# Decoder layer: quantised attention, quantised gated layers, top-two routed expert feed-forward

A Trainium2 kernel in raw Bass, and a series of changes to it. Each change is traced through the code, then its result is given.

The kernel runs one decoder layer over 2048 tokens on five hand-written engine queues inside one `nc.Block()`. Attention, a pair of quantised layers and a routed feed-forward with 1024 expert slots follow one another in five large SBUF slabs, which are viewed anew in each phase, and in the eight banks of `PS`. Named semaphores order the queues against each other, and `Own` makes a queue wait for its own instruction. In the last phase `slab[2]` first holds the raw first weight as `WRAW1`, which the scalar queue squares for a norm and the tensor queue transposes in 16 groups. Its lower half then becomes `XG`, which is filled with zeros, gathered by slot index, passed through both feed-forward products and scattered back to `out`.

## The inputs

The reference program's inputs, by name, type and shape:

~~~text
x: float32 [4, 512, 512]
fside_BxS2xS2_0: float32 [4, 512, 512]
ctx_1024: float32 [4, 512, 256]
L0_attn_q_weight: float32 [512, 512]
L0_attn_k_weight: float32 [512, 512]
L0_attn_v_weight: float32 [512, 512]
L0_attn_o_weight: float32 [512, 512]
L0_attn_q_bias: float32 [512]
L0_attn_k_bias: float32 [512]
L0_attn_v_bias: float32 [512]
L0_attn_o_bias: float32 [512]
L0_ffn_router_w: float32 [8, 512]
L0_ffn_w1: float32 [2048, 512]
L0_ffn_b1: float32 [2048]
L0_ffn_w2: float32 [512, 2048]
L0_ffn_b2: float32 [512]
~~~

## The kernel

This version passes the check below. Parts that the changes do not touch are left out, as marked.

~~~python
from contextlib import ExitStack
import concourse.bass as bass
from concourse import mybir
F32, BF16, F16, U32 = mybir.dt.float32, mybir.dt.bfloat16, mybir.dt.float16, mybir.dt.uint32
ALU, ACT, AX = mybir.AluOpType, mybir.ActivationFunctionType, mybir.AxisListType
RMAX = bass.bass_isa.ReduceOp.max
P = 128
B, S, D = 4, 512, 512
T = B * S
NT = T // P
CT = D // P
HEADS, DH = 32, 16
CHUNK = 64
NC = T // CHUNK
GH = 4
NG = HEADS // GH
NI = B * NG
KB = S // P
QMAX = 7.0
ROUND = 12582912.0
TWO_ONES = 1.0 + 0x3F80 / 2.0 ** 23
LN_EPS = 1e-5
W_TOP, H_TOP = 2.0 ** 14, 2.0 ** 15
X_NORM = 23.0
HALVES = ((0, 0), (0, 1), (1, 0))
E, CAP, FF = 8, 128, 2048
SLOTS = E * CAP
ST = SLOTS // P
FT = FF // P
FFH = D // 2
EPS = 1e-6
Q8 = 127.0
RING = 4
MROW = 96
Q_PARTS = (0, 0, 0, 1, 1, 2)
K_PARTS = (0, 1, 2, 0, 1, 0)
class Own:
    def __init__(self, eng, sem):
        self.eng, self.sem, self.n = eng, sem, 0
    def __call__(self, ins):
        self.n += 1
        ins.then_inc(self.sem, 1)
        self.eng.wait_ge(self.sem, self.n)
def decoder_kernel(nc, x, fside, ctxw, wq, wk, wv, wo, bq, bk, bv, bo, router, w1, b1, w2, b2, out):
    ctx = ExitStack()
    with ctx:
        def sb(name, shape, dt=F32):
            return ctx.enter_context(nc.sbuf_tensor(name, shape, dt))
        def sem(name):
            return ctx.enter_context(nc.semaphore(name))
        def dram(name, shape, dt=F32):
            return nc.dram_tensor(name, shape, dt, kind="Internal").ap()
        slab = [sb(f"slab{i}", [P, 8192]) for i in range(5)]
        X = slab[0][:, :].rearrange("p (t d) -> p t d", d=D)
        HT = slab[1][:, :].rearrange("p (b c t) -> p b c t", b=B, c=CT)
        QT = slab[2][:, 0:4096].bitcast(BF16).rearrange("p (b c t) -> p b c t", b=B, c=CT)
        QTF = slab[2][:, 0:4096].bitcast(BF16)
        XF = [slab[2][:, 4096:6144], slab[2][:, 6144:8192], slab[1][:, 6144:8192]]
        SPLIT = slab[1][:, 0:6144].bitcast(BF16).rearrange("p (r s t) -> p r s t", r=2, s=3)
        WT3 = slab[3][:, 0:6144].rearrange("p (m i o) -> p m i o", m=3, i=CT)
        WR = slab[4][:, 0:4096].rearrange("p (r o d) -> p r o d", r=2, o=CT)
        WI = slab[4][:, 4096:6144].bitcast(BF16).rearrange("p (r o d) -> p r o d", r=2, o=CT)
        WTMP = slab[4][:, 6144:8192].rearrange("p (o d) -> p o d", o=CT)
        V = slab[4][:, :].rearrange("p (b g k c) -> p b g k c", b=B, g=NG, k=KB)
        CBB = slab[3][:, :].rearrange("p (t d) -> p t d", d=D)
        QP = slab[2][:, 0:4096].bitcast(BF16).rearrange("p (r h q) -> p r h q", r=RING, h=GH)
        KP = slab[2][:, 4096:8192].bitcast(BF16).rearrange("p (r h q) -> p r h q", r=RING, h=GH)
        PROB = slab[3][:, :].rearrange("p (k h q) -> p k h q", k=KB, h=GH)
        CTX = slab[1][:, :].rearrange("p (g q) -> p g q", q=S)
        H2 = slab[1][:, :].rearrange("p (t d) -> p t d", d=D)
        DIN = (D, FFH)
        def tiles(n, lo, width, dt=F32):
            a = slab[n][:, lo:lo + (width * 4 if dt == F32 else width * 2)]
            a = a if dt == F32 else a.bitcast(dt)
            return a.rearrange("p (t d) -> p t d", t=4)
        def turned(n, lo, w):
            return slab[n][:, lo:lo + w * 2].bitcast(BF16).rearrange("p (i t) -> p i t", i=w // P)
        LSTEPS = 2 * B
        def chain(n):
            return n % 2
        def layer(n):
            return (n // 2) % 2
        def batch(n):
            return 2 * (n % 2) + n // 4
        def width(n):
            return DIN[layer(n)]
        OWN_SLAB = (2, 4)
        LW = [[tiles(3, 4096 * c + 2048 * a, DIN[a]) for a in range(2)] for c in range(2)]
        LA = [tiles(3, 4096 * c + 3072, FFH) for c in range(2)]
        LXQ = [[tiles(m, 0, w, BF16) for w in DIN] for m in OWN_SLAB]
        LWQ = [[tiles(m, 1024, w, BF16) for w in DIN] for m in OWN_SLAB]
        LXT = [[turned(m, 2048, w) for w in DIN] for m in OWN_SLAB]
        LWT = [[turned(m, 3072, w) for w in DIN] for m in OWN_SLAB]
        LXM = [slab[m][:, 2048:2560] for m in OWN_SLAB]
        LH = [tiles(m, 4096, D) for m in OWN_SLAB]
        DIAG = [slab[m][:, 6144:7680].rearrange("p (a d) -> p a d", a=3) for m in OWN_SLAB]
        ROWW = [slab[m][:, 7680:8192] for m in OWN_SLAB]
        def xin(n):
            return H2[:, 4 * batch(n):4 * batch(n) + 4] if layer(n) == 0 else LA[chain(n)]
        WRAW1 = slab[2][:, :].rearrange("p (j d) -> p j d", d=D)
        WRAW2 = slab[1][:, :].rearrange("p (o f) -> p o f", o=CT)
        def halves(ap, n):
            return ap.bitcast(F16).rearrange("p (s n f) -> p s n f", s=2, n=n)
        W1T, W2T = halves(slab[3][:, :], CT), halves(slab[4][:, :], FT)
        XG = slab[2][:, 0:4096].rearrange("p (t d) -> p t d", d=D)
        XGT = halves(slab[2][:, 4096:8192], CT)
        HID = [halves(slab[n][:, :], FT) for n in range(2)]
        SPREAD = slab[4][:, 0:DH * P]
        DENS, RECIP = slab[4][:, 2048:2560], slab[4][:, 2560:3072]
        EARLY = NI - RING
        ROWS_A = (B - 1) * NG * GH
        WB = sb("WB", [P, 4, CT, D], BF16)
        WOT = sb("WOT", [P, CT, D])
        HB = sb("HB", [P, 4, D])
        SWV, SWO = sb("SWV", [P, D]), sb("SWO", [P, D])
        identf, ones = sb("identf", [P, P]), sb("ones", [P, P])
        identb = sb("identb", [P, P], BF16)
        LWM = [HB[:, 0], HB[:, 1]]
        CXS = HB[:, 0:2]
        VST = HB[:, 2:4].rearrange("p r (k h c) -> p r k h c", k=KB, h=GH)
# ... lines 121 to 129 left out
        AQ, BQ = sb("AQ", [P, 2, CT, NC]), sb("BQ", [P, 2, CT, NC])
        NM = SWV[:, 144:144 + 16 * RING].rearrange("p (r n) -> p r n", r=RING)
        MS = SWV[:, 128:144].bitcast(BF16)
        MT = SWV[0:32, 0:128].bitcast(BF16).rearrange("p (a q) -> p a q", a=2)
# ... lines 134 to 154 left out
        RWT = route(CT, 32)
        LG, PR = route(NT, E), route(NT, E)
        mxl = route(NT)
        TOP, IDX = route(NT, E), route(NT, E, dt=U32)
        idxf = route(2, NT)
        iota8 = route(E, dt=F32)
        OH = route(2 * NT, E)
        OHB = route(2 * NT, E, dt=BF16)
        CUMA, CUMB, TOT = route(2 * NT, E), route(2 * NT, E), route(2 * NT, E)
# ... lines 164 to 168 left out
        META = route(NT, 4)
        SMETA = route(ST, 4)
        sid = route(ST, dt=U32)
        RWRAW = route(D)
        LGT = route(S)
# ... lines 174 to 181 left out
        WBANK = (0, 1, 6, 7)
        b2row = WOT[:, 0]
        YR = WOT[:, 1:3]
        PS = ctx.enter_context(nc.psum_tensor("PS", [P, 8, 512], F32))
        WTRB = PS[:, 4:6, :].rearrange("p a b -> p (a b)").bitcast(BF16).rearrange("p (i o) -> p i o", i=CT)
        QKS = [dram(f"{n}_split", [3, NI, GH * DH, S], BF16) for n in "qk"]
        CVD = [dram(f"chunk_bias_rows{n}", [NC, D]) for n in range(2)]
        METAD = dram("slot_tokens", [SLOTS, 4])
        CBT = small["mn"][:, :].rearrange("p (c n) -> p c n", c=CT)
        DEN = dram("denominators", [NI * GH, S])
        BCN = B * CT * (S // CHUNK)
        def bc(ap):
            return ap.unsqueeze(2).broadcast_to([P, ap.shape[1], CHUNK])
        def by_chain(ap):
            return ap.rearrange("p (a b t) -> p a b t", a=2, b=2)
        def by_chunk(ap):
            return ap.rearrange("p (n k) -> p n k", k=CHUNK)
        def over_channels(ap):
            return ap[:, :].rearrange("p (b c n) -> p c b n", b=B, c=CT)
        Q_DVE, Q_ACT = 100, 28
        def quantised(lo, hi):
            a = slab[1][:, CHUNK * lo:CHUNK * hi]
            return a, by_chunk(a)
# ... lines 205 to 238 left out
        l_wmax, l_mm, l_h, l_silu, l_diagw = sem("l_wmax"), sem("l_mm"), sem("l_h"), sem("l_silu"), sem("l_diagw")
        x2_done, x2_out, w1_in, w2_in, b12_in, rw_in, meta_init = (
            sem(n) for n in ("x2_done", "x2_out", "w1_in", "w2_in", "b12_in", "rw_in", "meta_init"))
        lgt_ready, logit_tr, wt_tr, wt_out, rwt_ready, logit_mm, lg_ready, lg_exp = (
            sem(n) for n in ("lgt_ready", "logit_tr", "wt_tr", "wt_out", "rwt_ready", "logit_mm", "lg_ready", "lg_exp"))
        oh_ready, cum_ready, any_ready, rank_ready, dest_ready, meta_out, meta_in = (
            sem(n) for n in ("oh_ready", "cum_ready", "any_ready", "rank_ready", "dest_ready", "meta_out", "meta_in"))
        sid_ready, xg_zero = sem("sid_ready"), sem("xg_zero")
        xg_in = [sem(f"xg_in{t}") for t in range(ST)]
        sq_ready, b1_ready, f_top, f_scales, wt_lo, x_lo, gelu_done, hid_lo = (
            sem(n) for n in ("sq_ready", "b1_ready", "f_top", "f_scales", "wt_lo", "x_lo", "gelu_done", "hid_lo"))
        f1_mm, gelu_out, f2_mm, y_ready, y_out = (sem(n) for n in ("f1_mm", "gelu_out", "f2_mm", "y_ready", "y_out"))
        def steps(eng, body):
            for i in range(RING):
                body(i, i)
            with eng.Fori(1, NI // RING - 1) as n:
                for r in range(RING):
                    body(n * RING + r, r)
            for i in range(NI - RING, NI):
                body(i, i % RING)
        ORDER = [(0, 0), (1, 0), (0, 1), (1, 1), (2, 0), (2, 1), (3, 0), (3, 1)]
        DONE = {k: ORDER.index((k, 1)) for k in range(KB)}
        FIRST, TURNED = 12, 8
        TURN = [("S", 1 + (n + FIRST) // 16, (n + FIRST) % 16) for n in range(16)]
        TURN.insert(TURNED, ("M", 1, 0))
        LEAD = [(2 * s + (2 * s >= TURNED), 2 * s + 2 + (2 * s + 2 >= TURNED)) for s in range(8)]
        SBANK = (0, 1, 7)
        def previous(n):
            n -= {0: 2, 1: 2, 2: 5}.get(n, 3)
            return n % len(TURN), n // len(TURN)
        NORM_BANKS = 3 * SBANK + (2, 3, 4, 5) + SBANK
        SPREADS = {1: 1, 2: 1, 3: 1, 5: 1, 6: 1, 7: 1}
        def norm_banks(k):
            return 4 if k < 3 else 2
        def v_bank(t):
            return 4 * (1 - t // 2 % 2) + t % 2
        def exists(j):
            return not isinstance(j, int) or 0 <= j < NI
        def turns(i, lo=0, hi=len(TURN)):
            for n in range(lo, hi):
                kind, ahead, m = TURN[n]
                if exists(i + ahead):
                    yield kind, i + ahead, m, n
        def wait(eng, semaphore, value):
            if not isinstance(value, int) or value > 0:
                eng.wait_ge(semaphore, value)
        block = ctx.enter_context(nc.Block())
        @block.sync
        def _(sp):
            weights = (wq, wk, wv, wo)
            def load_w(m):
                if m >= 2:
                    sp.dma_start(WR[:, m % 2], weights[m].rearrange("(o p) d -> p o d", p=P)).then_inc(w_in[m], 16)
                    return
                for g in range(2):
                    for h in range(GH):
                        sp.dma_start(WR[64 * g + h:64 * g + 64:GH, m % 2],
                                     weights[m].rearrange("(o g h j) d -> g h j o d", g=2, h=GH, j=DH)[g, h]
                                     ).then_inc(w_in[m], 16)
            def load_x(b):
                sp.dma_start(X[:, 4 * b:4 * b + 4], x[b].rearrange("(t p) d -> p t d", p=P)).then_inc(x_in[b], 16)
# ... lines 300 to 342 left out
            def send_maxima(j, r):
                wait(sp, mt_copied, j + 1)
                sp.dma_start(QP[MROW:MROW + 2, r % RING].rearrange("a h (t q) -> a (h t) q", t=4),
                             MT[:, r % 2]).then_inc(mrow_in[r % 2], 16)
            def send_context(i, r):
                sp.wait_ge(cx_copied, i + 1)
                g = (i - r % 2) // 2 if isinstance(i, int) else (i - r % 2) * S
                for h in range(GH):
                    p0 = 64 * (r % 2) + DH * h
                    dst = CTX[p0:p0 + DH, g] if isinstance(i, int) else slab[1][p0:p0 + DH, bass.ds((i - r % 2) * (S // 2), S)]
                    sp.dma_start(dst, CXS[32 * h:32 * h + DH, r % 2]).then_inc(cx_out[r % 2], 16)
                sp.dma_start(DEN[bass.ds(i * GH, GH)], CXS[DH:P:32, r % 2]).then_inc(cx_out[r % 2], 16)
# ... lines 355 to 383 left out
            sp.dma_start(RWRAW[0:E], router).then_inc(rw_in, 16)
            sp.dma_start(b1col[:, :], b1.rearrange("(j p) -> p j", p=P), allow_slow_non_contiguous=True).then_inc(b12_in, 16)
            sp.dma_start(b2row, b2.unsqueeze(0).broadcast_to([P, D])).then_inc(b12_in, 16)
            sp.wait_ge(x2_done, 3)
# ... lines 388 to 399 left out
        def _(pool):
# ... lines 401 to 404 left out
            own(nc.gpsimd.memset(half[:, :], -0.5))
            nc.gpsimd.memset(ones[:, :], 1.0).then_inc(consts, 1)
            own(nc.gpsimd.memset(rnd[:, 0:1], ROUND))
            nc.gpsimd.memset(rnd[:, 1:2], -ROUND).then_inc(consts, 1)
            def inv_std(lo, hi, k):
                pool.wait_ge(ve_ready, k)
                r, v, h = (by_chain(a[:, :])[:, :, lo:hi] for a in (rstd, ve, half))
                nc.gpsimd.tensor_tensor(r, v, h, ALU.pow).then_inc(rstd_ready, 1)
            def quantise(k):
                pool.wait_ge(tm_ready, k)
                nc.gpsimd.partition_all_reduce(tmaxb[:, :], tm[:, :], P, RMAX).then_inc(tmax_ready, 1)
            inv_std(0, 2, 1)
            for k, v in enumerate((bq, bk)):
                for g in range(2):
                    for h in range(GH):
                        pool.dma_start(bcol[64 * g + h:64 * g + 64:GH, k],
                                       v.rearrange("(o g h j) -> g h j o", g=2, h=GH, j=DH)[g, h],
                                       allow_slow_non_contiguous=True).then_inc(bcol_in, 16)
            quantise(1)
            def third(k):
                pool.wait_ge(qk_m, k + 1)
                nc.gpsimd.tensor_tensor(SPLIT[:, k % 2, 2], XF[k % 3], SPLIT[:, k % 2, 1],
                                        ALU.subtract).then_inc(qk_l, 1)
            pool.wait_ge(cbb_in, 32)
            for t in range(NT):
                if t % 2 == 0 and t:
                    third(t // 2 - 1)
                pool.wait_ge(v_scaled, t + 1)
                nc.gpsimd.tensor_tensor(V[:, t // KB, :, t % KB], HB[:, t % 4].rearrange("p (g c) -> p g c", g=NG),
                                        CBB[:, t].rearrange("p (g c) -> p g c", g=NG), ALU.add).then_inc(v_added, 1)
            third(7)
            pool.wait_ge(v_added, NT)
            own(nc.gpsimd.memset(VST[:, :, :, :, DH:32], 1.0))
            def body(i, r):
                wait(pool, pv_done, KB * (i - 1))
                src = slab[4][:, bass.ds(i * (KB * 64), KB * 64)].rearrange("p (k h j) -> p k h j", k=KB, h=GH)
                for k in range(KB):
# ... lines 442 to 448 left out
            quantise(2)
            pool.wait_ge(cbb_in, 64)
            for t in range(NT):
                pool.wait_ge(o_scaled, t + 1)
                nc.gpsimd.tensor_tensor(HB[:, t % 4], HB[:, t % 4], CBB[:, t], ALU.add).then_inc(o_added, 1)
            inv_std(0, 1, 2)
            own(nc.gpsimd.memset(ls[:, :], 0.5))
            def root(n):
                w = width(n) // P
                pool.wait_ge(l_ratio, n + 1)
                nc.gpsimd.tensor_tensor(lsi[:, 0:w], lr[:, 0:w], ls[:, 0:w], ALU.pow).then_inc(l_root, 1)
            def weight_diagonal(n):
                c = chain(n)
                pool.wait_ge(l_scale, n + 1)
                nc.gpsimd.tensor_tensor(DIAG[c][:, 2].rearrange("p (o q) -> p o q", q=P),
                                        identf[:, :].unsqueeze(1).broadcast_to([P, CT, P]),
                                        lsc[c][:, 1].unsqueeze(2).broadcast_to([P, CT, P]), ALU.mult).then_inc(l_diagw, 1)
# ... lines 466 to 475 left out
                                        pattern=[[1, P]], channel_multiplier=-1))
            own(nc.gpsimd.memset(onesb[:, :], 1.0))
            own(nc.gpsimd.iota(sid, pattern=[[0, ST]], base=T, channel_multiplier=0))
            own(nc.gpsimd.tensor_copy(SMETA[:, :, 0], sid))
            nc.gpsimd.memset(SMETA[:, :, 1:4], 0.0).then_inc(sid_ready, 1)
            own(nc.gpsimd.iota(dest, pattern=[[P, NT]], base=0, channel_multiplier=1))
            own(nc.gpsimd.tensor_copy(META[:, :, 0], dest))
            own(nc.gpsimd.iota(dest[:, 0:E], pattern=[[1, E]], base=0, channel_multiplier=0))
            nc.gpsimd.tensor_copy(iota8, dest[:, 0:E]).then_inc(sid_ready, 1)
            def largest(k, lo, hi):
                own(nc.gpsimd.partition_all_reduce(ftop[:, lo:hi], fsum[:, lo:hi], P, RMAX))
                own(nc.gpsimd.tensor_scalar(froot[:, k:k + 1], ftop[:, lo:lo + 1], 1e-30, None, ALU.max))
                nc.gpsimd.tensor_tensor(froot[:, k:k + 1], froot[:, k:k + 1], half[:, 0:1], ALU.pow).then_inc(f_top, 1)
            pool.wait_ge(sq_ready, 1)
            pool.wait_ge(b1_ready, 1)
            largest(0, 0, 2)
            pool.wait_ge(dest_ready, 1)
            pool.wait_ge(meta_init, 16)
            for t in range(NT):
                nc.gpsimd.indirect_dma_start(METAD, bass.IndirectOffsetOnAxis(dest[:, t:t + 1], 0), META[:, t], None,
                                             bounds_check=SLOTS - 1, oob_is_err=False).then_inc(meta_out, 16)
                if t == NT // 2:
                    pool.wait_ge(sq_ready, 2)
                    largest(1, 2, 3)
            pool.wait_ge(wt_tr, 16)
            nc.gpsimd.memset(XG, 0.0).then_inc(xg_zero, 1)
            pool.wait_ge(xg_zero, 1)
            pool.wait_ge(sid_ready, 3)
            pool.wait_ge(x2_out, 16 * B)
            rows = out.rearrange("b s d -> (b s) d")
            for t in range(ST):
                nc.gpsimd.indirect_dma_start(XG[:, t], None, rows, bass.IndirectOffsetOnAxis(sid[:, t:t + 1], 0),
                                             bounds_check=T - 1, oob_is_err=False).then_inc(xg_in[t], 16)
            for t in range(ST):
                pool.wait_ge(y_ready, t + 1)
                nc.gpsimd.indirect_dma_start(rows, bass.IndirectOffsetOnAxis(sid[:, t:t + 1], 0), XG[:, t], None,
                                             bounds_check=T - 1, oob_is_err=False).then_inc(y_out, 16)
        @block.vector
        def _(dve):
# ... lines 515 to 517 left out
            def weight(m):
                dve.wait_ge(w_in[m], 16 if m >= 2 else 128)
                own(nc.vector.tensor_reduce(wamax[:, :], WR[:, m % 2], AX.X, ALU.max, apply_absolute_value=True))
                own(nc.vector.tensor_scalar(sw[:, m], wamax[:, :], 1.0 / QMAX, 1e-9, ALU.mult, ALU.max))
                nc.vector.reciprocal(swi[:, m], sw[:, m]).then_inc(sw_ready, 1)
            def statistics(lo, hi):
                for t in range(lo, hi):
                    ins = nc.vector.bn_stats(stats[:, t], X[:, t])
                own(ins)
            def moments(lo, hi):
                for t in range(NT):
                    if lo <= t // KB % 2 < hi:
                        ins = nc.vector.bn_aggr(mv[:, t], stats[:, t])
                own(ins)
                nc.vector.tensor_scalar(by_chain(ve[:, :])[:, :, lo:hi], by_chain(mv[:, :, 1])[:, :, lo:hi], LN_EPS, None,
                                        ALU.add).then_inc(ve_ready, 1)
            def norm(k):
                if k == 1:
                    for b in range(B):
                        dve.wait_ge(x_in[b], 16)
                        statistics(KB * b, KB * b + KB)
                    moments(0, 2)
                dve.wait_ge(rstd_ready, (1, 5)[k - 1])
                for t in range(NT):
                    if t >= 4:
                        dve.wait_ge(rows_tr, NT * (k - 1) + t - 3)
                    nc.vector.tensor_scalar(HB[:, t % 4], X[:, t], mv[:, t, 0:1], rstd[:, t:t + 1],
                                            ALU.subtract, ALU.mult).then_inc(rows_ready, 1)
            def extremes(b):
                lo, hi = b * BCN // B, (b + 1) * BCN // B
                _, v = quantised(lo, hi)
                nc.vector.tensor_reduce(small["mx"][:, lo:hi], v, AX.X, ALU.max)
                own(nc.vector.tensor_reduce(small["mn"][:, lo:hi], v, AX.X, ALU.min))
            def quantise(k):
# ... lines 552 to 558 left out
                nc.vector.tensor_reduce(tm[:, :].rearrange("p (b n) -> p b n", b=B),
                                        s["cmax"][:, :].rearrange("p (b c n) -> p b n c", b=B, c=CT), AX.X,
                                        ALU.max).then_inc(tm_ready, 1)
                nc.vector.tensor_copy(flat["mn"].rearrange("p (c b n) -> p c b n", b=B, c=CT),
                                      over_channels(s["cbias"])).then_inc(cbt_ready, 1)
                own(nc.vector.memset(flat["pw"], 2.0 ** -7))
                dve.wait_ge(tmax_ready, k)
                def each_tile(ap):
                    return ap[:, :].rearrange("p (b n) -> p b n", b=B).unsqueeze(2).broadcast_to([P, B, CT, NC // B])
                def four(ap):
                    return ap[:, :].rearrange("p (b c n) -> p b c n", b=B, c=CT)
                own(nc.vector.tensor_copy(four(s["mx"]), each_tile(tmaxb)))
                def passes(j, dst):
                    return nc.vector.scalar_tensor_tensor(flat[dst], flat["cmax"], 2.0 ** (7 - j), flat["mx"],
                                                          ALU.mult, ALU.is_gt)
# ... lines 574 to 588 left out
                if k == 2:
                    dve.wait_ge(cb_ready, 4)
                    dve.wait_ge(bo_in, 16)
                    nc.vector.tensor_tensor(cbrow[:, :], PS[0:NC, 7, :], cbrow[:, :], ALU.add).then_inc(cbrow_ready, 1)
                part, v = quantised(0, Q_DVE)
                own(nc.vector.tensor_tensor(v, v, bc(s["cbias"][:, 0:Q_DVE]), ALU.subtract))
# ... lines 595 to 633 left out
            def rest(k):
                dve.wait_ge(qk_h, k + 1)
                nc.vector.tensor_tensor(XF[k % 3], XF[k % 3], SPLIT[:, k % 2, 0], ALU.subtract).then_inc(qk_r, 1)
            def v_rows(t):
                dve.wait_ge(v_mm, t + 1)
                if t >= 4:
                    dve.wait_ge(v_added, t - 3)
                nc.vector.scalar_tensor_tensor(HB[:, t % 4], PS[:, v_bank(t)], s0col[:, t:t + 1], SWV[:, :],
                                               ALU.mult, ALU.mult).then_inc(v_scaled, 1)
# ... lines 643 to 695 left out
            def residual(t):
                dve.wait_ge(o_added, t + 1)
                nc.vector.tensor_tensor(X[:, t], X[:, t], HB[:, t % 4], ALU.add).then_inc(x1_done, 1)
# ... lines 699 to 712 left out
            def second_norm(n):
                dve.wait_ge(rstd_ready, 2 + n // 4)
                for t in range(4 * batch(n), 4 * batch(n) + 4):
                    ins = nc.vector.tensor_scalar(H2[:, t], X[:, t], mv[:, t, 0:1], rstd[:, t:t + 1], ALU.subtract,
                                                  ALU.mult)
                own(ins)
            def weight_maxima(n):
                dve.wait_ge(lw_in[n % 4], 16 * (n // 4 + 1))
                nc.vector.tensor_reduce(LWM[chain(n)][:, 0:width(n)],
                                        LW[chain(n)][layer(n)].rearrange("p t d -> p d t"), AX.X, ALU.max,
                                        apply_absolute_value=True).then_inc(l_wmax, 1)
# ... lines 724 to 739 left out
            def scales(n):
                c, w, xi, wi = chain(n), width(n), xin(n), LW[chain(n)][layer(n)]
                ic = w // P
                nc.vector.tensor_reduce(LXM[c][:, 0:w], xi.rearrange("p t d -> p d t"), AX.X, ALU.max,
                                        apply_absolute_value=True).then_inc(l_max, 1)
                dve.wait_ge(l_maxt, n + 1)
                own(nc.vector.tensor_reduce(lmax[:, :, 0:ic], PS[:, 4 * c:4 * c + 2, 0:w].rearrange(
# ... lines 747 to 763 left out
            def steps_of_rounding(n):
# ... lines 765 to 768 left out
                own(nc.vector.tensor_scalar(lsc[c], lmax, EPS, 1.0 / Q8, ALU.max, ALU.mult))
                nc.vector.reciprocal(lin[c], lsc[c]).then_inc(l_scale, 1)
                dve.wait_ge(l_scale, n + 1)
                for t in range(4):
                    ins = nc.vector.tensor_scalar(xi[:, t], xi[:, t], lin[c][:, 0, t:t + 1], ROUND, ALU.mult, ALU.add)
                own(ins)
                nc.vector.tensor_scalar(LXQ[c][layer(n)], xi, ROUND, None, ALU.subtract).then_inc(l_xq, 1)
            def product(n):
                c = chain(n)
                dve.wait_ge(l_out, 3 * n + 3)
                for t in range(4):
                    dve.wait_ge(l_mm, 4 * n + t + 1)
                    nc.vector.scalar_tensor_tensor(LH[c][:, t], PS[:, 4 * c + (2, 3, 0, 1)[t]], lsc[c][:, 0, t:t + 1],
                                                   ROWW[c], ALU.mult, ALU.mult).then_inc(l_h, 1)
# ... lines 783 to 807 left out
            dve.wait_ge(b12_in, 32)
            nc.vector.tensor_reduce(fsum[:, 1:2], b1col[:, :], AX.X, ALU.max, apply_absolute_value=True).then_inc(b1_ready, 1)
            own(nc.vector.memset(RWT, 0.0))
            dve.wait_ge(rwt_ready, 1)
# ... lines 812 to 817 left out
            own(nc.vector.tensor_reduce(mxl, LG, AX.X, ALU.max))
            nc.vector.tensor_tensor(LG, LG, mxl.unsqueeze(2).broadcast_to([P, NT, E]), ALU.subtract).then_inc(lg_ready, 1)
            dve.wait_ge(lg_exp, 1)
            own(nc.vector.tensor_reduce(mxl, PR, AX.X, ALU.add))
            own(nc.vector.reciprocal(wgt, mxl))
# ... lines 823 to 834 left out
            nc.vector.tensor_copy(OHB, OH).then_inc(oh_ready, 1)
            def prefix(total, a, b, count):
                src, step = total, 1
                while step < count:
                    dst = a if src is not a else b
                    own(nc.vector.tensor_copy(dst[:, 0:step], src[:, 0:step]))
                    own(nc.vector.tensor_tensor(dst[:, step:count], src[:, step:count], src[:, 0:count - step], ALU.add))
                    src, step = dst, 2 * step
                return src
            dve.wait_ge(f_top, 1)
            own(nc.vector.tensor_scalar(fw[:, 0:1], froot[:, 0:1], W_TOP, None, ALU.mult))
            own(nc.vector.reciprocal(fbound[:, 0:1], froot[:, 0:1]))
            own(nc.vector.tensor_scalar(fback1, fbound[:, 0:1], 1.0 / W_TOP, None, ALU.mult))
            own(nc.vector.scalar_tensor_tensor(fbound[:, 1:2], fbound[:, 0:1], X_NORM, ftop[:, 1:2], ALU.mult, ALU.add))
            own(nc.vector.reciprocal(fhid, fbound[:, 1:2]))
            nc.vector.tensor_scalar(fhid, fhid, H_TOP, None, ALU.mult).then_inc(f_scales, 1)
            dve.wait_ge(cum_ready, 2)
            own(nc.vector.tensor_copy(TOT, PS[:, 3, 0:2 * NT * E].rearrange("p (t e) -> p t e", e=E)))
            at_end = prefix(TOT, CUMA, CUMB, 2 * NT)
            own(nc.vector.tensor_tensor(TOT, at_end, TOT, ALU.subtract))
            own(nc.vector.tensor_tensor(CUMB, PS[:, 2, 0:2 * NT * E].rearrange("p (t e) -> p t e", e=E), TOT, ALU.add))
            own(nc.vector.tensor_tensor(CUMA, CUMB, OH, ALU.mult))
            own(nc.vector.tensor_reduce(cnt, CUMA, AX.X, ALU.add))
            own(nc.vector.tensor_scalar(keep, cnt, float(CAP), None, ALU.is_le))
            own(nc.vector.tensor_tensor(anyk, keep[:, 0:NT], keep[:, NT:2 * NT], ALU.max))
            nc.vector.tensor_copy(anyb, anyk).then_inc(any_ready, 1)
            own(nc.vector.tensor_tensor(cnt[:, 0:NT], keep[:, 0:NT], TOP[:, :, 0], ALU.mult))
            own(nc.vector.tensor_tensor(cnt[:, NT:2 * NT], keep[:, NT:2 * NT], TOP[:, :, 1], ALU.mult))
# ... lines 863 to 870 left out
            own(nc.vector.scalar_tensor_tensor(mxl, mxl, -1.0 - 2 * SLOTS, anyk, ALU.add, ALU.mult))
            nc.vector.tensor_scalar(dest, mxl, float(2 * SLOTS), None, ALU.add).then_inc(dest_ready, 1)
            def low(n):
                part = W1T[:, :, :, P * n:P * n + P] if n < FT else W2T[:, :, n - FT]
                ps = PS[:, WBANK[n % 4]]
                ps = ps.rearrange("p (c q) -> p c q", c=CT) if n < FT else ps
                dve.wait_ge(wt_out, n + 1)
                nc.vector.scalar_tensor_tensor(part[:, 1], ps, fw[:, n // FT:n // FT + 1], part[:, 0], ALU.mult,
                                               ALU.subtract).then_inc(wt_lo, 1)
            dve.wait_ge(f_scales, 1)
            for n in range(FT):
                low(n)
            dve.wait_ge(f_top, 2)
            own(nc.vector.tensor_scalar(fw[:, 1:2], froot[:, 1:2], W_TOP, None, ALU.mult))
            own(nc.vector.reciprocal(fback2, froot[:, 1:2]))
            nc.vector.scalar_tensor_tensor(fback2, fback2, 1.0 / (W_TOP * H_TOP), fbound[:, 1:2], ALU.mult,
                                           ALU.mult).then_inc(f_scales, 1)
            for n in range(FT, 2 * FT):
                if n == 2 * FT - 3:
                    dve.wait_ge(meta_in, 16)
                    nc.vector.tensor_copy(sid, SMETA[:, :, 0]).then_inc(sid_ready, 1)
                low(n)
            dve.wait_ge(f_scales, 2)
            def low_rows(t):
                dve.wait_ge(rows_out, 2 * NT + t + 1)
                nc.vector.tensor_tensor(XGT[:, 1, :, P * t:P * t + P], PS[:, 6 + t % 2].rearrange("p (c q) -> p c q", c=CT),
                                        XGT[:, 0, :, P * t:P * t + P], ALU.subtract).then_inc(x_lo, 1)
            for t in range(ST):
                dve.wait_ge(xg_in[t], 16)
# ... lines 900 to 905 left out
            for n in range(2 * FT):
                h, j = n // FT, n % FT
                dve.wait_ge(gelu_out, n + 1)
                nc.vector.scalar_tensor_tensor(HID[h][:, 1, j], HB[:, n % 4], fhid, HID[h][:, 0, j], ALU.mult,
                                               ALU.subtract).then_inc(hid_lo, 1)
            for t in range(ST):
                dve.wait_ge(f2_mm, t + 1)
                own(nc.vector.scalar_tensor_tensor(YR[:, t % 2], PS[:, 4 + t % 2], fback2, b2row, ALU.mult, ALU.add))
                nc.vector.scalar_tensor_tensor(XG[:, t], YR[:, t % 2], SMETA[:, t, 1:2], XG[:, t], ALU.mult,
                                               ALU.add).then_inc(y_ready, 1)
        @block.tensor
        def _(pe):
# ... lines 918 to 931 left out
            def norm(k, count=NT, first=0):
                for t in range(first, count):
                    n = NT * (k - 1) + t
                    pe.wait_ge(rows_ready, n + 1)
                    banks = norm_banks(k)
                    if t >= banks:
                        pe.wait_ge(rows_out, n - banks + 1)
                        if k == 3:
                            pe.wait_ge(x_lo, t - 1)
                    for c in range(CT):
                        ins = nc.tensor.transpose(PS[:, 8 - banks + t % banks, P * c:P * c + P], HB[:, t % 4, P * c:P * c + P], identf[:, :])
                    ins.then_inc(rows_tr, 1)
# ... lines 944 to 953 left out
            for n in range(2):
                nc.tensor.matmul(PS[:, 3 + n, :], ones[:, :], HB[:, 2 * n], start=True, stop=True).then_inc(swrow_ready, 1)
            pe.wait_ge(cbt_ready, 1)
            for m in range(2):
# ... lines 958 to 985 left out
            pe.wait_ge(at_ready, 1)
            def ahead(i, r, lo, hi):
                for kind, j, m, n in turns(i, lo, hi):
                    was, item = previous(n)
# ... lines 990 to 1038 left out
            def spread(lo, hi):
                for n in range(lo, hi):
# ... lines 1041 to 1051 left out
                    nc.tensor.matmul(PS[:, NORM_BANKS[n]], SPREAD[0:rows, P * n:P * n + P], RECIP[0:rows],
                                     start=True, stop=True).then_inc(rb_mm, 1)
            ahead(-2, -2, 0, len(TURN))
            ahead(-1, -1, 0, len(TURN))
# ... lines 1056 to 1086 left out
            def spread_roots(n):
                c, w = chain(n), width(n)
                pe.wait_ge(l_diag, n + 1)
                for a in range(2):
                    nc.tensor.matmul(PS[:, 4 * c + 2 + a, 0:w], ones[:, :], DIAG[c][:, a, 0:w], start=True,
                                     stop=True).then_inc(l_row, 1)
            def turn(n, k):
                c = chain(n)
# ... lines 1095 to 1105 left out
            for n in range(LSTEPS):
                c, ic, more = chain(n), width(n) // P, n + 1 < LSTEPS
                pe.wait_ge(l_diagw, n + 1)
                nc.tensor.matmul(PS[:, 4 * c, :], ones[:, :], DIAG[c][:, 2], start=True, stop=True).then_inc(l_rowt, 1)
                if more:
                    turn_maxima(n + 1)
# ... lines 1112 to 1136 left out
                ins = nc.tensor.transpose(PS[:, 0, P * q:P * q + P], LGT[:, P * q:P * q + P], identf[:, :])
            ins.then_inc(logit_tr, 1)
            pe.wait_ge(oh_ready, 1)
            for a, m in enumerate((tri, onesb)):
                nc.tensor.matmul(PS[:, 2 + a, 0:2 * NT * E], m[:, :], OHB.rearrange("p t e -> p (t e)"), start=True,
                                 stop=True).then_inc(cum_ready, 1)
            pe.wait_ge(any_ready, 1)
            for a, m in enumerate((tri, onesb)):
                nc.tensor.matmul(PS[:, 4 + a, 0:NT], m[:, :], anyb, start=True, stop=True).then_inc(rank_ready, 1)
            for n in range(2 * FT):
                if n % FT == 0:
                    pe.wait_ge((w1_in, w2_in)[n // FT], 16)
                if n >= 4:
                    pe.wait_ge(wt_lo, n - 3)
                for i in range(CT):
                    raw = WRAW1[:, n, P * i:P * i + P] if n < FT else WRAW2[:, i, P * (n - FT):P * (n - FT) + P]
                    ins = nc.tensor.transpose(PS[:, WBANK[n % 4], P * i:P * i + P], raw, identf[:, :])
                ins.then_inc(wt_tr, 1)
            pe.wait_ge(wt_lo, 2 * FT)
            norm(3, ST // 2)
            pe.wait_ge(x_lo, ST // 2)
            for n in range(2 * FT):
                h, j = n // FT, n % FT
                if n == 3:
                    norm(3, ST, ST // 2)
                if n == FT:
                    pe.wait_ge(x_lo, ST)
                if n >= 4:
                    pe.wait_ge(gelu_done, n - 3)
                for i in range(CT):
                    for a, b in HALVES:
# ... lines 1168 to 1170 left out
            for k in range(ST):
                h, t = k // 4, k % 4
                pe.wait_ge(hid_lo, FT * (h + 1))
                if k >= 2:
                    pe.wait_ge(y_ready, k - 1)
# ... lines 1176 to 1181 left out
        def _(act):
            def weight(m):
                act.wait_ge(wb_tr, m + 1)
                nc.scalar.activation(WB[:, m], WTRB, ACT.Copy).then_inc(wb_out, 1)
                act.wait_ge(wo_tr, m + 1)
                nc.scalar.activation(WT3[:, m] if m < 3 else WOT[:, :, :], PS[:, 0:4, :], ACT.Copy).then_inc(wo_out, 1)
            def norm(k, dst=HT, count=NT):
                for t in range(count):
                    n = NT * (k - 1) + t
                    act.wait_ge(rows_tr, n + 1)
                    nc.scalar.activation(HT[:, t // 4, :, P * (t % 4):P * (t % 4) + P] if dst is HT
                                         else dst[:, 0, :, P * t:P * t + P], PS[:, 8 - norm_banks(k) + t % norm_banks(k)].rearrange(
                                             "p (c q) -> p c q", c=CT), ACT.Copy).then_inc(rows_out, 1)
# ... lines 1195 to 1236 left out
            def second(k):
                act.wait_ge(qk_r, k + 1)
                nc.scalar.activation(SPLIT[:, k % 2, 1], XF[k % 3], ACT.Copy).then_inc(qk_m, 1)
# ... lines 1240 to 1249 left out
            def copy_context(i, r):
                act.wait_ge(pv_done, KB * i + KB)
                wait(act, cx_out[r % 2], 40 * (i - r % 2))
                nc.scalar.activation(CXS[:, r % 2], PS[:, 6, :], ACT.Copy).then_inc(cx_copied, 1)
            def body(i, r):
                for s, (k, pair) in enumerate(ORDER):
                    act.wait_ge(st_ready, 8 * i + s + 1)
                    if pair == 0:
                        wait(act, pv_done, KB * (i - 1) + k + 1)
                    nc.scalar.activation(PROB[:, k, 2 * pair:2 * pair + 2], PS[:, 2 + 2 * (s % 2):4 + 2 * (s % 2), :],
                                         ACT.Exp).then_inc(probs, 1)
                    if s == 2 and not (isinstance(i, int) and i == 0):
                        copy_context(i - 1, (r - 1) % RING)
# ... lines 1263 to 1265 left out
            def silu(n):
                act.wait_ge(l_h, 4 * n + 4)
                gate = LH[chain(n)][:, :, 0:FFH]
                nc.scalar.activation(gate, gate, ACT.Silu).then_inc(l_silu, 1)
# ... lines 1270 to 1280 left out
                nc.scalar.activation(ROWW[c], PS[:, 4 * c], ACT.Copy).then_inc(l_out, 1)
                for k, dst in enumerate((LXT, LWT)):
                    ps = PS[:, 4 * c + 2 * (1 - k):4 * c + 2 * (1 - k) + 2].rearrange("p a b -> p (a b)").bitcast(BF16)
                    act.wait_ge(l_qt, 2 * n + k + 1)
                    nc.scalar.activation(dst[c][a], ps[:, 0:4 * width(n)].rearrange("p (i t) -> p i t", t=S),
                                         ACT.Copy).then_inc(l_out, 1)
            norm(2)
            act.wait_ge(l_h, 8 * B)
            act.wait_ge(x2_done, B)
            act.wait_ge(w1_in, 16)
            nc.scalar.activation(slab[3][:, :], slab[2][:, :], ACT.Square, accum_out=fsum[:, 0:1]).then_inc(sq_ready, 1)
            act.wait_ge(lg_ready, 1)
            nc.scalar.activation(PR, LG, ACT.Exp).then_inc(lg_exp, 1)
            act.wait_ge(w2_in, 16)
            nc.scalar.activation(slab[4][:, :], slab[1][:, :], ACT.Square, accum_out=fsum[:, 2:3]).then_inc(sq_ready, 1)
            act.wait_ge(sq_ready, 2)
            for n in range(2 * FT):
                if n % FT == 0:
                    act.wait_ge(f_scales, n // FT + 1)
                act.wait_ge(wt_tr, n + 1)
                ps = PS[:, WBANK[n % 4]]
                if n < FT:
                    dst, ps = W1T[:, 0, :, P * n:P * n + P], ps.rearrange("p (c q) -> p c q", c=CT)
                else:
                    dst = W2T[:, 0, n - FT]
                nc.scalar.activation(dst, ps, ACT.Copy, scale=fw[:, n // FT:n // FT + 1]).then_inc(wt_out, 1)
            norm(3, XGT, ST)
            act.wait_ge(b12_in, 32)
            act.wait_ge(x2_out, 16 * B)
            for n in range(2 * FT):
                h, j = n // FT, n % FT
                act.wait_ge(f1_mm, n + 1)
                if n >= 4:
                    act.wait_ge(hid_lo, n - 3)
                nc.scalar.activation(HB[:, n % 4], PS[:, n % 4], ACT.Gelu, bias=b1col[:, j:j + 1],
                                     scale=fback1).then_inc(gelu_done, 1)
                act.wait_ge(gelu_done, n + 1)
                nc.scalar.activation(HID[h][:, 0, j], HB[:, n % 4], ACT.Copy, scale=fhid).then_inc(gelu_out, 1)
_INS = ["x", "fside_BxS2xS2_0", "ctx_1024", "L0_attn_q_weight", "L0_attn_k_weight", "L0_attn_v_weight",
        "L0_attn_o_weight", "L0_attn_q_bias", "L0_attn_k_bias", "L0_attn_v_bias", "L0_attn_o_bias",
        "L0_ffn_router_w", "L0_ffn_w1", "L0_ffn_b1", "L0_ffn_w2", "L0_ffn_b2"]
def kernel(**inputs):
# ... lines 1323 to 1328 left out
    for name in _INS:
        a = _np.ascontiguousarray(inputs[name])
        arrays[f"in_{name}"] = a
        args.append(nc.dram_tensor(f"in_{name}", a.shape, _mybir.dt.from_np(a.dtype), kind="ExternalInput").ap())
    args.append(nc.dram_tensor("out_dram", (4, 512, 512), _mybir.dt.float32, kind="ExternalOutput").ap())
# ... lines 1334 to 1337 left out
~~~

## The check

Each version is built for the chip and then run in the instruction-level simulator with its race detector on. The run must end, and the outputs must be finite and agree with the reference within bounds. A version can fail by a data race (a PSUM bank conflict among them), a semaphore race, a deadlock, NaN or inf, wrong values, a read of memory that it has not written, or a refusal by the build. The simulator fills memory that was never written with NaN and refuses most reads of bytes that still belong to an earlier tile.

## Change 1, to the kernel above

~~~diff
--- before.py
+++ after.py
@@ -245,8 +245,8 @@
             sem(n) for n in ("oh_ready", "cum_ready", "any_ready", "rank_ready", "dest_ready", "meta_out", "meta_in"))
         sid_ready, xg_zero = sem("sid_ready"), sem("xg_zero")
         xg_in = [sem(f"xg_in{t}") for t in range(ST)]
-        sq_ready, b1_ready, f_top, f_scales, wt_lo, x_lo, gelu_done, hid_lo = (
-            sem(n) for n in ("sq_ready", "b1_ready", "f_top", "f_scales", "wt_lo", "x_lo", "gelu_done", "hid_lo"))
+        sq_ready, b1_ready, f_mm, f_sum, f_top, f_scales, wt_lo, x_lo, gelu_done, hid_lo = (
+            sem(n) for n in ("sq_ready", "b1_ready", "f_mm", "f_sum", "f_top", "f_scales", "wt_lo", "x_lo", "gelu_done", "hid_lo"))
         f1_mm, gelu_out, f2_mm, y_ready, y_out = (sem(n) for n in ("f1_mm", "gelu_out", "f2_mm", "y_ready", "y_out"))
         def steps(eng, body):
             for i in range(RING):
@@ -482,23 +482,16 @@
             own(nc.gpsimd.tensor_copy(META[:, :, 0], dest))
             own(nc.gpsimd.iota(dest[:, 0:E], pattern=[[1, E]], base=0, channel_multiplier=0))
             nc.gpsimd.tensor_copy(iota8, dest[:, 0:E]).then_inc(sid_ready, 1)
-            def largest(k, lo, hi):
-                own(nc.gpsimd.partition_all_reduce(ftop[:, lo:hi], fsum[:, lo:hi], P, RMAX))
-                own(nc.gpsimd.tensor_scalar(froot[:, k:k + 1], ftop[:, lo:lo + 1], 1e-30, None, ALU.max))
+            def root_of_norm(k):
+                pool.wait_ge(f_sum, k + 1)
                 nc.gpsimd.tensor_tensor(froot[:, k:k + 1], froot[:, k:k + 1], half[:, 0:1], ALU.pow).then_inc(f_top, 1)
-            pool.wait_ge(sq_ready, 1)
-            pool.wait_ge(b1_ready, 1)
-            largest(0, 0, 2)
             pool.wait_ge(dest_ready, 1)
             pool.wait_ge(meta_init, 16)
             for t in range(NT):
                 nc.gpsimd.indirect_dma_start(METAD, bass.IndirectOffsetOnAxis(dest[:, t:t + 1], 0), META[:, t], None,
                                              bounds_check=SLOTS - 1, oob_is_err=False).then_inc(meta_out, 16)
-                if t == NT // 2:
-                    pool.wait_ge(sq_ready, 2)
-                    largest(1, 2, 3)
-            pool.wait_ge(wt_tr, 16)
-            nc.gpsimd.memset(XG, 0.0).then_inc(xg_zero, 1)
+                if t in (0, 4):
+                    root_of_norm(t // 4)
             pool.wait_ge(xg_zero, 1)
             pool.wait_ge(sid_ready, 3)
             pool.wait_ge(x2_out, 16 * B)
@@ -841,13 +834,6 @@
                     own(nc.vector.tensor_tensor(dst[:, step:count], src[:, step:count], src[:, 0:count - step], ALU.add))
                     src, step = dst, 2 * step
                 return src
-            dve.wait_ge(f_top, 1)
-            own(nc.vector.tensor_scalar(fw[:, 0:1], froot[:, 0:1], W_TOP, None, ALU.mult))
-            own(nc.vector.reciprocal(fbound[:, 0:1], froot[:, 0:1]))
-            own(nc.vector.tensor_scalar(fback1, fbound[:, 0:1], 1.0 / W_TOP, None, ALU.mult))
-            own(nc.vector.scalar_tensor_tensor(fbound[:, 1:2], fbound[:, 0:1], X_NORM, ftop[:, 1:2], ALU.mult, ALU.add))
-            own(nc.vector.reciprocal(fhid, fbound[:, 1:2]))
-            nc.vector.tensor_scalar(fhid, fhid, H_TOP, None, ALU.mult).then_inc(f_scales, 1)
             dve.wait_ge(cum_ready, 2)
             own(nc.vector.tensor_copy(TOT, PS[:, 3, 0:2 * NT * E].rearrange("p (t e) -> p t e", e=E)))
             at_end = prefix(TOT, CUMA, CUMB, 2 * NT)
@@ -877,9 +863,23 @@
                 dve.wait_ge(wt_out, n + 1)
                 nc.vector.scalar_tensor_tensor(part[:, 1], ps, fw[:, n // FT:n // FT + 1], part[:, 0], ALU.mult,
                                                ALU.subtract).then_inc(wt_lo, 1)
+            dve.wait_ge(f_mm, 1)
+            own(nc.vector.tensor_copy(ftop[:, 0:2], PS[:, 3, 256:258]))
+            nc.vector.tensor_scalar(froot[:, 0:1], ftop[:, 0:1], 1e-30, None, ALU.max).then_inc(f_sum, 1)
+            dve.wait_ge(f_top, 1)
+            own(nc.vector.tensor_scalar(fw[:, 0:1], froot[:, 0:1], W_TOP, None, ALU.mult))
+            own(nc.vector.reciprocal(fbound[:, 0:1], froot[:, 0:1]))
+            own(nc.vector.tensor_scalar(fback1, fbound[:, 0:1], 1.0 / W_TOP, None, ALU.mult))
+            own(nc.vector.scalar_tensor_tensor(fbound[:, 1:2], fbound[:, 0:1], X_NORM, ftop[:, 1:2], ALU.mult, ALU.add))
+            own(nc.vector.reciprocal(fhid, fbound[:, 1:2]))
+            nc.vector.tensor_scalar(fhid, fhid, H_TOP, None, ALU.mult).then_inc(f_scales, 1)
+            dve.wait_ge(f_mm, 2)
+            nc.vector.tensor_scalar(froot[:, 1:2], PS[:, 3, 258:259], 1e-30, None, ALU.max).then_inc(f_sum, 1)
             dve.wait_ge(f_scales, 1)
             for n in range(FT):
                 low(n)
+            dve.wait_ge(wt_tr, FT)
+            nc.vector.memset(XG, 0.0).then_inc(xg_zero, 1)
             dve.wait_ge(f_top, 2)
             own(nc.vector.tensor_scalar(fw[:, 1:2], froot[:, 1:2], W_TOP, None, ALU.mult))
             own(nc.vector.reciprocal(fback2, froot[:, 1:2]))
@@ -1143,6 +1143,11 @@
             pe.wait_ge(any_ready, 1)
             for a, m in enumerate((tri, onesb)):
                 nc.tensor.matmul(PS[:, 4 + a, 0:NT], m[:, :], anyb, start=True, stop=True).then_inc(rank_ready, 1)
+            pe.wait_ge(b1_ready, 1)
+            pe.wait_ge(any_ready, 1)
+            for k, (lo, hi) in enumerate(((0, 2), (2, 3))):
+                pe.wait_ge(sq_ready, k + 1)
+                nc.tensor.matmul(PS[:, 3, 256 + lo:256 + hi], ones[:, :], fsum[:, lo:hi], start=True, stop=True).then_inc(f_mm, 1)
             for n in range(2 * FT):
                 if n % FT == 0:
                     pe.wait_ge((w1_in, w2_in)[n // FT], 16)
@@ -1287,10 +1292,10 @@
             norm(2)
             act.wait_ge(l_h, 8 * B)
             act.wait_ge(x2_done, B)
+            act.wait_ge(lg_ready, 1)
+            nc.scalar.activation(PR, LG, ACT.Exp).then_inc(lg_exp, 1)
             act.wait_ge(w1_in, 16)
             nc.scalar.activation(slab[3][:, :], slab[2][:, :], ACT.Square, accum_out=fsum[:, 0:1]).then_inc(sq_ready, 1)
-            act.wait_ge(lg_ready, 1)
-            nc.scalar.activation(PR, LG, ACT.Exp).then_inc(lg_exp, 1)
             act.wait_ge(w2_in, 16)
             nc.scalar.activation(slab[4][:, :], slab[1][:, :], ACT.Square, accum_out=fsum[:, 2:3]).then_inc(sq_ready, 1)
             act.wait_ge(sq_ready, 2)
~~~

The change replaces the pool's `partition_all_reduce` by two ones-matmuls into bank 3 of `PS`, moves the `XG` memset to the vector queue and reorders the scalar queue. Two things are to be checked: whether each vector access to bank 3 is ordered against both `f_mm` matmuls, and whether the waits on `sq_ready`, `f_mm`, `f_sum`, `f_top` and `f_scales` form no cycle.

Both new matmuls write bank 3 through `PS[:, 3, 256 + lo:256 + hi]`: columns 256 and 257 for `k` = 0, column 258 for `k` = 1. The older read of that bank, into `TOT`, precedes `any_ready`, which the tensor queue awaits. `own(nc.vector.tensor_copy(ftop[:, 0:2], PS[:, 3, 256:258]))` waits for `f_mm` at 1, so it follows the first matmul. The second matmul adds only the wait for `sq_ready` at 2, which the scalar queue raises without regard to that copy. `f_sum`, raised after the copy, is awaited by the pool alone.

So the second write and the copy can meet in bank 3 on all 128 partitions. Disjoint columns do not help: the Trainium skill, on its page "PSUM — Partial Sum Buffer", counts a TensorE write against a VectorE read in one bank and quadrant as a collision.

The waits form no cycle. `sq_ready` leads to `f_mm`, `f_sum`, `f_top` and `f_scales` in turn, and the scalar queue awaits `f_scales` after both squares. The unordered bank access decides.

Verdict: it fails with a data race.

Result: the version failed with a data race.

~~~text
PsumBankConflict: PSUM bank conflict (core 0): PE WRITE(PS) and the earlier DVE READ(PS) both use PSUM bank 3, partitions 0-31, and nothing orders them: the earlier instruction is DVE instruction #1252 and engine PE is only synchronized with DVE instructions through #1233. Two engines may not access one 2048-byte PSUM bank within the same 32-partition quadrant at the same time, reads included and whether or not their bytes overlap (here partitions 0-127 on DVE and 0-127 on PE): the bank is one single-ported RAM per partition and the hardware does not arbitrate. On trn2 the NEFF runs to completion and NRT reports TRAINIUM_NC_ERROR_TYPE_PSUM_COLLISION (NRT_EXEC_COMPLETED_WITH_ERR, code 1004), a colliding read can return corrupted data and a colliding Activation or DVE write is mostly dropped; measured for every pairing of a PE write, an Activation read or write and a DVE read or write in one block, clean across quadrants and across banks. Order the two with a semaphore wait, or put them on different banks. (neuron-cc's scheduler fences such pairs, in a pass concourse does not run; Tile serializes the accesses to each PSUM bank.)
[cut]
~~~

## Change 2, to the kernel above

~~~diff
--- before.py
+++ after.py
@@ -245,8 +245,8 @@
             sem(n) for n in ("oh_ready", "cum_ready", "any_ready", "rank_ready", "dest_ready", "meta_out", "meta_in"))
         sid_ready, xg_zero = sem("sid_ready"), sem("xg_zero")
         xg_in = [sem(f"xg_in{t}") for t in range(ST)]
-        sq_ready, b1_ready, f_top, f_scales, wt_lo, x_lo, gelu_done, hid_lo = (
-            sem(n) for n in ("sq_ready", "b1_ready", "f_top", "f_scales", "wt_lo", "x_lo", "gelu_done", "hid_lo"))
+        sq_ready, b1_ready, f_mm, f_sum, f_top, f_scales, wt_lo, x_lo, gelu_done, hid_lo = (
+            sem(n) for n in ("sq_ready", "b1_ready", "f_mm", "f_sum", "f_top", "f_scales", "wt_lo", "x_lo", "gelu_done", "hid_lo"))
         f1_mm, gelu_out, f2_mm, y_ready, y_out = (sem(n) for n in ("f1_mm", "gelu_out", "f2_mm", "y_ready", "y_out"))
         def steps(eng, body):
             for i in range(RING):
@@ -482,23 +482,16 @@
             own(nc.gpsimd.tensor_copy(META[:, :, 0], dest))
             own(nc.gpsimd.iota(dest[:, 0:E], pattern=[[1, E]], base=0, channel_multiplier=0))
             nc.gpsimd.tensor_copy(iota8, dest[:, 0:E]).then_inc(sid_ready, 1)
-            def largest(k, lo, hi):
-                own(nc.gpsimd.partition_all_reduce(ftop[:, lo:hi], fsum[:, lo:hi], P, RMAX))
-                own(nc.gpsimd.tensor_scalar(froot[:, k:k + 1], ftop[:, lo:lo + 1], 1e-30, None, ALU.max))
+            def root_of_norm(k):
+                pool.wait_ge(f_sum, k + 1)
                 nc.gpsimd.tensor_tensor(froot[:, k:k + 1], froot[:, k:k + 1], half[:, 0:1], ALU.pow).then_inc(f_top, 1)
-            pool.wait_ge(sq_ready, 1)
-            pool.wait_ge(b1_ready, 1)
-            largest(0, 0, 2)
             pool.wait_ge(dest_ready, 1)
             pool.wait_ge(meta_init, 16)
             for t in range(NT):
                 nc.gpsimd.indirect_dma_start(METAD, bass.IndirectOffsetOnAxis(dest[:, t:t + 1], 0), META[:, t], None,
                                              bounds_check=SLOTS - 1, oob_is_err=False).then_inc(meta_out, 16)
-                if t == NT // 2:
-                    pool.wait_ge(sq_ready, 2)
-                    largest(1, 2, 3)
-            pool.wait_ge(wt_tr, 16)
-            nc.gpsimd.memset(XG, 0.0).then_inc(xg_zero, 1)
+                if t in (0, 4):
+                    root_of_norm(t // 4)
             pool.wait_ge(xg_zero, 1)
             pool.wait_ge(sid_ready, 3)
             pool.wait_ge(x2_out, 16 * B)
@@ -841,13 +834,6 @@
                     own(nc.vector.tensor_tensor(dst[:, step:count], src[:, step:count], src[:, 0:count - step], ALU.add))
                     src, step = dst, 2 * step
                 return src
-            dve.wait_ge(f_top, 1)
-            own(nc.vector.tensor_scalar(fw[:, 0:1], froot[:, 0:1], W_TOP, None, ALU.mult))
-            own(nc.vector.reciprocal(fbound[:, 0:1], froot[:, 0:1]))
-            own(nc.vector.tensor_scalar(fback1, fbound[:, 0:1], 1.0 / W_TOP, None, ALU.mult))
-            own(nc.vector.scalar_tensor_tensor(fbound[:, 1:2], fbound[:, 0:1], X_NORM, ftop[:, 1:2], ALU.mult, ALU.add))
-            own(nc.vector.reciprocal(fhid, fbound[:, 1:2]))
-            nc.vector.tensor_scalar(fhid, fhid, H_TOP, None, ALU.mult).then_inc(f_scales, 1)
             dve.wait_ge(cum_ready, 2)
             own(nc.vector.tensor_copy(TOT, PS[:, 3, 0:2 * NT * E].rearrange("p (t e) -> p t e", e=E)))
             at_end = prefix(TOT, CUMA, CUMB, 2 * NT)
@@ -877,9 +863,23 @@
                 dve.wait_ge(wt_out, n + 1)
                 nc.vector.scalar_tensor_tensor(part[:, 1], ps, fw[:, n // FT:n // FT + 1], part[:, 0], ALU.mult,
                                                ALU.subtract).then_inc(wt_lo, 1)
+            dve.wait_ge(f_mm, 1)
+            own(nc.vector.tensor_copy(ftop[:, 0:2], PS[:, 3, 256:258]))
+            nc.vector.tensor_scalar(froot[:, 0:1], ftop[:, 0:1], 1e-30, None, ALU.max).then_inc(f_sum, 1)
+            dve.wait_ge(f_top, 1)
+            own(nc.vector.tensor_scalar(fw[:, 0:1], froot[:, 0:1], W_TOP, None, ALU.mult))
+            own(nc.vector.reciprocal(fbound[:, 0:1], froot[:, 0:1]))
+            own(nc.vector.tensor_scalar(fback1, fbound[:, 0:1], 1.0 / W_TOP, None, ALU.mult))
+            own(nc.vector.scalar_tensor_tensor(fbound[:, 1:2], fbound[:, 0:1], X_NORM, ftop[:, 1:2], ALU.mult, ALU.add))
+            own(nc.vector.reciprocal(fhid, fbound[:, 1:2]))
+            nc.vector.tensor_scalar(fhid, fhid, H_TOP, None, ALU.mult).then_inc(f_scales, 1)
+            dve.wait_ge(f_mm, 2)
+            nc.vector.tensor_scalar(froot[:, 1:2], PS[:, 2, 258:259], 1e-30, None, ALU.max).then_inc(f_sum, 1)
             dve.wait_ge(f_scales, 1)
             for n in range(FT):
                 low(n)
+            dve.wait_ge(wt_tr, FT)
+            nc.vector.memset(XG, 0.0).then_inc(xg_zero, 1)
             dve.wait_ge(f_top, 2)
             own(nc.vector.tensor_scalar(fw[:, 1:2], froot[:, 1:2], W_TOP, None, ALU.mult))
             own(nc.vector.reciprocal(fback2, froot[:, 1:2]))
@@ -1143,6 +1143,11 @@
             pe.wait_ge(any_ready, 1)
             for a, m in enumerate((tri, onesb)):
                 nc.tensor.matmul(PS[:, 4 + a, 0:NT], m[:, :], anyb, start=True, stop=True).then_inc(rank_ready, 1)
+            pe.wait_ge(b1_ready, 1)
+            pe.wait_ge(any_ready, 1)
+            for k, (lo, hi) in enumerate(((0, 2), (2, 3))):
+                pe.wait_ge(sq_ready, k + 1)
+                nc.tensor.matmul(PS[:, 3 - k, 256 + lo:256 + hi], ones[:, :], fsum[:, lo:hi], start=True, stop=True).then_inc(f_mm, 1)
             for n in range(2 * FT):
                 if n % FT == 0:
                     pe.wait_ge((w1_in, w2_in)[n // FT], 16)
@@ -1287,10 +1292,10 @@
             norm(2)
             act.wait_ge(l_h, 8 * B)
             act.wait_ge(x2_done, B)
+            act.wait_ge(lg_ready, 1)
+            nc.scalar.activation(PR, LG, ACT.Exp).then_inc(lg_exp, 1)
             act.wait_ge(w1_in, 16)
             nc.scalar.activation(slab[3][:, :], slab[2][:, :], ACT.Square, accum_out=fsum[:, 0:1]).then_inc(sq_ready, 1)
-            act.wait_ge(lg_ready, 1)
-            nc.scalar.activation(PR, LG, ACT.Exp).then_inc(lg_exp, 1)
             act.wait_ge(w2_in, 16)
             nc.scalar.activation(slab[4][:, :], slab[1][:, :], ACT.Square, accum_out=fsum[:, 2:3]).then_inc(sq_ready, 1)
             act.wait_ge(sq_ready, 2)
~~~

The change replaces the pool's `partition_all_reduce` by ones-matmuls into banks 3 and 2 of `PS`, moves the `XG` memset to the vector queue and reorders the scalar queue. Two things are to be checked: whether each matmul is ordered against every vector read of its bank, and whether the `XG` memset follows all reads of `WRAW1` in those bytes and precedes the gathers.

The matmul for `k` = 0 writes `PS[:, 3 - k, 256 + lo:256 + hi]` in bank 3, columns 256 and 257; for `k` = 1 it writes bank 2, column 258. The earlier vector reads, into `TOT` from bank 3 and `CUMB` from bank 2, cover columns 0 to 255. Both sit under `own` before the copy that raises `any_ready`, which the tensor queue awaits. The read of bank 3 waits for `f_mm` at 1 and that of bank 2 for `f_mm` at 2. The second matmul can overlap the first read, but in another bank. The product loop feeding `PS[:, n % 4]` stands behind `pe.wait_ge(wt_lo, 2 * FT)`, raised after both reads: the copy is closed by `own`, the other by `f_sum` and `f_top` at 2.

`WRAW1` has 16 blocks of 512 columns, and each transpose group raises `wt_tr` once, so `dve.wait_ge(wt_tr, FT)` covers all 16. The scalar square of `slab[2]` precedes `f_mm` at 1 through `sq_ready`. The pool's fill is gone, so the vector memset makes the one increment that `pool.wait_ge(xg_zero, 1)` needs, and the gathers follow that wait.

Verdict: it passes the check.

Result: the version passed the check.

## Change 3, on top of change 2

~~~diff
--- before.py
+++ after.py
@@ -878,8 +878,6 @@
             dve.wait_ge(f_scales, 1)
             for n in range(FT):
                 low(n)
-            dve.wait_ge(wt_tr, FT)
-            nc.vector.memset(XG, 0.0).then_inc(xg_zero, 1)
             dve.wait_ge(f_top, 2)
             own(nc.vector.tensor_scalar(fw[:, 1:2], froot[:, 1:2], W_TOP, None, ALU.mult))
             own(nc.vector.reciprocal(fback2, froot[:, 1:2]))
~~~

The change removes from the vector queue the wait for `wt_tr` at `FT` and the memset of `XG` that increments `xg_zero`. Two things are to be checked: whether some remaining instruction raises `xg_zero` to the value in `pool.wait_ge(xg_zero, 1)`, and whether rows of `XG` that the bounds-checked gathers skip hold defined, finite values when they are read.

In the version it starts from, the pool's memset is already gone and the vector memset makes the single increment of `xg_zero`. The diff deletes that memset, so the count stays 0 against `pool.wait_ge(xg_zero, 1)`. The pool has by then issued its 16 scatters and both `root_of_norm` calls, so `f_top` reaches 2 and the vector queue runs through all 32 `low` calls. It then stops at `dve.wait_ge(xg_in[t], 16)` for `t` = 0, since the eight gathers stand behind the pool's wait and `xg_in[0]` stays 0.

The tensor queue has passed `wt_lo` at 32 and enters `norm(3, ST // 2)` with `n` = 32, where it awaits `rows_ready` at 33; the two earlier norms gave 32. The scalar queue awaits `rows_tr` at 33 from that transpose. Scalar waits for tensor, tensor for vector, vector for the gathers, and the gathers for a zero count.

Rows that a gather skips would keep finite `WRAW1` values, so no undefined read arises there. The stopped pool never reaches that point.

Verdict: it deadlocks.

Result: the version deadlocked.

~~~text
DeadlockException: Deadlock detected!
simulate(): machine quiescent with 29 timeline(s) still parked — deadlock:
  core 0 I-2916: parked on SemWait { wait: SyncWait { sync_type: semaphore, id: 227, ant_name: Some("xg_in0"), wait_mode: sem_ge_imm, wait_value: Some(16), wait_reg: None }, receive_overhead_ns: 11 }
  core 0 I-5645: parked on DeviceAcquire { device: Engine { engine: PE, component: WAIT_STAGE }, role: OTHER, parts: DeviceParts { mask: 65535, mode: 0 } }
  core 0 I-5645: parked on SemWait { wait: SyncWait { sync_type: semaphore, id: 122, ant_name: Some("rows_ready"), wait_mode: sem_ge_imm, wait_value: Some(33), wait_reg: None }, receive_overhead_ns: 29 }
  core 0 I-5646: parked on DeviceAcquire { device: Engine { engine: PE, component: WAIT_STAGE }, role: OTHER, parts: DeviceParts { mask: 65535, mode: 0 } }
[cut]
~~~
